# A change to a kernel

A Trainium2 kernel in Tile for eight cores. Each change is traced through the code before it is run; then its result is given, and at the end why.

## The inputs

From the reference program:

~~~python
kernel_name = 'mk_conv_seq_d1_conv_nchw256_40551f'
~~~

The reference program's inputs, by name, type and shape, before any split over the cores:

~~~text
x: bfloat16 [16, 256, 96, 96]
L0_conv_prototypes: bfloat16 [1, 16, 256]
L0_conv_pos_embed: bfloat16 [1, 256, 64, 64]
L0_conv_q_w: bfloat16 [256, 256]
L0_conv_q_b: bfloat16 [256]
L0_conv_k_w: bfloat16 [256, 256]
L0_conv_k_b: bfloat16 [256]
L0_conv_v_w: bfloat16 [256, 256]
L0_conv_v_b: bfloat16 [256]
L0_conv_out_w: bfloat16 [256, 256]
L0_conv_out_b: bfloat16 [256]
L0_conv_dw_w: bfloat16 [256, 1, 3, 3]
L0_conv_bn_g: bfloat16 [256]
L0_conv_bn_b: bfloat16 [256]
L0_conv_bn_mean: bfloat16 [256]
L0_conv_bn_var: bfloat16 [256]
L0_conv_gn_g: bfloat16 [256]
L0_conv_gn_b: bfloat16 [256]
~~~

## The kernel

This version passes the check below.

~~~python
import numpy as np
import ml_dtypes
import concourse.bass as bass
from concourse import mybir
from concourse.expressions_rust import smax, smin
from concourse.libnrt import PhysicalAddress
from concourse.replica_groups import get_dma_mask_from_physical, logical_to_physical_core_id
BF = mybir.dt.bfloat16
F32 = mybir.dt.float32
ACT = mybir.ActivationFunctionType
ALU = mybir.AluOpType
AX = mybir.AxisListType
ET = mybir.EngineType
NCORES = 8
B, C, H, W, P = 16, 256, 96, 96, 16
HW = H * W
NA = 2
SR = H // NCORES
SP_ = SR * W
NS = 4
EPS = 1e-5
SCALE = C ** -0.5
def input_shard_spec():
    return {}
def _consts():
    ident = np.eye(128, dtype=np.float32)
    s0 = np.zeros((128, 98), np.float32)
    s1 = np.zeros((128, 98), np.float32)
    for w in range(96):
        s0[w, w + 1] = 1
        s1[w, w] = 1
    u6 = np.zeros((128, 96), np.float32)
    for w in range(96):
        k, r = divmod(w, 3)
        for j, v in {0: ((2 * k - 1, 1), (2 * k, 5)), 1: ((2 * k, 3), (2 * k + 1, 3)),
                     2: ((2 * k + 1, 5), (2 * k + 2, 1))}[r]:
            u6[min(max(j, 0), 63), w] += v
    e = np.zeros((128, 2, 192), np.float32)
    mo = np.zeros((128, 2), np.float32)
    for j in range(2):
        for r in range(4):
            dy = r - j
            for p in range(P):
                if 0 <= dy <= 2:
                    e[dy * 3 + 0, j, r * 16 + p] = 1
                    e[dy * 3 + 1, j, 64 + r * 16 + p] = 1
                    e[dy * 3 + 2, j, 128 + r * 16 + p] = 1
                if dy == 1:
                    mo[64 + r * 16 + p, j] = 1
    cb = np.concatenate([ident, s0, s1, u6, e.reshape(128, 384)], axis=1).astype(ml_dtypes.bfloat16)
    blk = np.kron(np.eye(4, dtype=np.float32), np.ones((32, 32), np.float32)) / (32.0 * HW)
    cf = np.concatenate([blk, mo], axis=1).astype(np.float32)
    m = np.ones((8, 14), np.float32)
    m[0, 0] = 0
    m[7, 13] = 0
    return cb, cf, m
def kernel(tc, ins, outs):
    nc = tc.nc
    out = outs[0]
    x = ins["x"]
    I = {k[len("L0_conv_"):]: v for k, v in ins.items() if k.startswith("L0_conv_")}
    cbn, cfn, mn = _consts()
    cb_d = nc.inline_tensor(cbn, name="cst_b")
    cf_d = nc.inline_tensor(cfn, name="cst_f")
    m_d = nc.inline_tensor(mn, name="cst_m")
    from contextlib import ExitStack
    with ExitStack() as es:
        sb = es.enter_context(tc.sbuf_pool(name="sb", bufs=1))
        wk = es.enter_context(tc.sbuf_pool(name="wk", bufs=2))
        pcv = es.enter_context(tc.psum_pool(name="pcv", bufs=2))
        py = es.enter_context(tc.psum_pool(name="py", bufs=2))
        pm = es.enter_context(tc.psum_pool(name="pm", bufs=2))
        pid = nc.sync.partition_id()
        slots = [sb.tile([128, HW], BF, name=f"slot{k}") for k in range(NS)]
        xB = [sb.tile([128, 2, HW], BF, name=f"xB{j}") for j in range(2)]
        xA = [sb.tile([128, 2, 14, W], BF, name=f"xA{b}") for b in range(NA)]
        stx = [sb.tile([128, 4], F32, name=f"stx{b}") for b in range(NA)]
        rst = [sb.tile([128, 8, 4], F32, name=f"rst{b}") for b in range(NA)]
        plm = sb.tile([96, SR * 16], BF, name="plm")
        PLB = sb.tile([96, 8, SR * 16], BF, name="PLB")
        cb = sb.tile([128, cbn.shape[1]], BF, name="cb")
        cf = sb.tile([128, cfn.shape[1]], F32, name="cf")
        mA = sb.tile([96, 14], F32, name="mA")
        prot = sb.tile([16, C], BF, name="prot")
        kw = sb.tile([128, 2, C], BF, name="kw")
        qw = sb.tile([128, 2, C + 1], BF, name="qw")
        vw = sb.tile([128, 2, C], BF, name="vw")
        ow = sb.tile([128, 2, C], BF, name="ow")
        dwr = sb.tile([128, 2, 9], BF, name="dwr")
        obr = sb.tile([1, C], BF, name="obr")
        posA = sb.tile([128, 2, 10, 64], BF, name="posA")
        names = ["k_b", "v_b", "bn_g", "bn_b", "bn_mean", "bn_var", "gn_g", "gn_b"]
        vc = sb.tile([128, len(names), 2], BF, name="vc")
        ident, S0, S1, U6 = cb[:, 0:128], cb[0:96, 128:226], cb[0:96, 226:324], cb[0:64, 324:420]
        E = [cb[0:9, 420 + 192 * j:612 + 192 * j] for j in range(2)]
        blk, mo = cf[:, 0:128], [cf[:, 128 + j:129 + j] for j in range(2)]
        xr = x.rearrange("b (h p) r w -> b p h r w", p=128)
        posr = I["pos_embed"].rearrange("o (h p) i j -> (o p) h i j", p=128)
        w2 = lambda n: I[n].rearrange("(h p) e -> p h e", p=128)
        v2 = lambda n: I[n].rearrange("(h p) -> p h", p=128)
        nc.sync.dma_start(out=prot[:], in_=I["prototypes"][0])
        nc.sync.dma_start(out=kw[:], in_=w2("k_w"))
        nc.sync.dma_start(out=qw[:, :, 0:C], in_=w2("q_w"))
        nc.scalar.dma_start(out=cb[:], in_=cb_d[:, :])
        with nc.allow_non_contiguous_dma("vectors"):
            nc.gpsimd.dma_start(out=qw[:, :, C], in_=v2("q_b"))
            for i, n in enumerate(names):
                nc.gpsimd.dma_start(out=vc[:, i, :], in_=v2(n))
            nc.gpsimd.dma_start(out=obr[:], in_=I["out_b"].rearrange("(o c) -> o c", o=1))
            nc.scalar.dma_start(out=dwr[:], in_=I["dw_w"].rearrange("(h p) o a b -> p h (o a b)", p=128))
        def load_strip(b):
            top = smax(pid * SR - 1, 0)
            bot = smin(pid * SR + SR, H - 1)
            nc.sync.dma_start(out=xA[b][:, :, 1:13, :], in_=xr[b][:, :, bass.ds(pid * SR, SR), :])
            nc.sync.dma_start(out=xA[b][:, :, 0:1, :], in_=xr[b][:, :, bass.ds(top, 1), :])
            nc.sync.dma_start(out=xA[b][:, :, 13:14, :], in_=xr[b][:, :, bass.ds(bot, 1), :])
        nc.sync.dma_start(out=posA[:, :, 1:9, :], in_=posr[:, :, bass.ds(pid * 8, 8), :])
        nc.sync.dma_start(out=posA[:, :, 0:1, :], in_=posr[:, :, bass.ds(smax(pid * 8 - 1, 0), 1), :])
        nc.sync.dma_start(out=posA[:, :, 9:10, :], in_=posr[:, :, bass.ds(smin(pid * 8 + 8, 63), 1), :])
        load_strip(0)
        nc.scalar.dma_start(out=vw[:], in_=w2("v_w"))
        nc.scalar.dma_start(out=ow[:], in_=w2("out_w"))
        nc.scalar.dma_start(out=cf[:], in_=cf_d[:, :])
        nc.sync.dma_start(out=mA[:], in_=m_d[bass.ds(pid, 1), :].broadcast_to([96, 14]))
        load_strip(1)
        for j in range(2):
            for hf in range(2):
                eng = nc.gpsimd if j == 0 else nc.vector
                eng.memset(xB[j][:, hf, :].bitcast(F32), 0.0)
        for j in range(2):
            bsrc = xr.rearrange("b p h r w -> b p h (r w)")[bass.ds(smin(pid * 2 + j, B - 1), 1)]
            for q in range(4):
                cs = slice(q * 24 * W, (q + 1) * 24 * W)
                nc.sync.dma_start(out=xB[j][:, :, cs], in_=bsrc[0][:, :, cs] if False else bsrc[:, :, :, cs].rearrange("o p h f -> (o p) h f"),
                                  cond=pid > 0)
        def rsqrt(v, n, tag):
            I32 = mybir.dt.int32
            y = wk.tile([128, n], F32, name="ry" + tag)
            t = wk.tile([128, n], F32, name="rt" + tag)
            nc.vector.tensor_scalar(out=y[:].bitcast(I32), in0=v.bitcast(I32), scalar1=1, scalar2=None, op0=ALU.arith_shift_right)
            nc.vector.tensor_scalar(out=y[:].bitcast(I32), in0=y[:].bitcast(I32), scalar1=-1.0, scalar2=float(0x5F3759DF), op0=ALU.mult, op1=ALU.add)
            for _ in range(3):
                nc.vector.tensor_tensor(out=t[:], in0=y[:], in1=y[:], op=ALU.mult)
                nc.vector.scalar_tensor_tensor(out=t[:], in0=t[:], scalar=-0.5, in1=v, op0=ALU.mult, op1=ALU.mult)
                nc.vector.scalar_tensor_tensor(out=y[:], in0=t[:], scalar=1.5, in1=y[:], op0=ALU.add, op1=ALU.mult)
            return y
        ones = sb.tile([1, 128], BF, name="ones")
        nc.vector.memset(ones[:], 1.0)
        kb_bc = sb.tile([128, 2, 16], BF, name="kb_bc")
        vb_bc = sb.tile([128, 2, 128], BF, name="vb_bc")
        for h in range(2):
            nc.vector.tensor_copy(out=kb_bc[:, h, :], in_=vc[:, 0, h:h + 1].broadcast_to([128, 16]))
            nc.vector.tensor_copy(out=vb_bc[:, h, :], in_=vc[:, 1, h:h + 1].broadcast_to([128, 128]))
        protT = sb.tile([128, 2, 16], BF, name="protT")
        for h in range(2):
            t = pm.tile([128, 16], BF, name="pm")
            nc.tensor.transpose(t[:], prot[:, h * 128:(h + 1) * 128], ident[0:16, 0:16])
            nc.vector.tensor_copy(out=protT[:, h, :], in_=t[:])
        Msb = sb.tile([128, 2, C + 1], BF, name="Msb")
        for h in range(2):
            t = pm.tile([128, C + 1], F32, name="pm")
            for d in range(2):
                nc.tensor.matmul(t[:], lhsT=kw[:, d, h * 128:(h + 1) * 128], rhs=qw[:, d, :], start=d == 0, stop=d == 1)
            nc.vector.tensor_copy(out=Msb[:, h, :], in_=t[:])
        AT = sb.tile([128, 2, 16], BF, name="AT")
        a0 = sb.tile([1, 16], BF, name="a0")
        for h in range(3):
            n, cs = (128, slice(h * 128, (h + 1) * 128)) if h < 2 else (1, slice(C, C + 1))
            t = pm.tile([128, 16], F32, name="pm")
            for d in range(2):
                nc.tensor.matmul(t[0:n, :], lhsT=Msb[:, d, cs], rhs=protT[:, d, :], start=d == 0, stop=False)
            for d in range(2):
                nc.tensor.matmul(t[0:n, :], lhsT=qw[:, d, cs], rhs=kb_bc[:, d, :], start=False, stop=d == 1)
            nc.vector.tensor_scalar(out=AT[:, h, :] if h < 2 else a0[:], in0=t[0:n, :], scalar1=SCALE, scalar2=None, op0=ALU.mult)
        t = pm.tile([64, 10, 16], F32, name="pm")
        for i in range(10):
            for h in range(2):
                nc.tensor.matmul(t[:, i, :], lhsT=posA[:, h, i, :], rhs=AT[:, h, :], start=h == 0, stop=False)
            nc.tensor.matmul(t[:, i, :], lhsT=ones[:, 0:64], rhs=a0[:], start=False, stop=True)
        GA = sb.tile([64, 160], BF, name="GA")
        nc.vector.tensor_copy(out=GA[:], in_=t[:].rearrange("p i q -> p (i q)"))
        t = pm.tile([96, 160], F32, name="pm")
        nc.tensor.matmul(t[:], lhsT=U6, rhs=GA[:], start=True, stop=True)
        t6 = sb.tile([96, 5, 2, 16], F32, name="t6")
        nc.vector.tensor_scalar(out=t6[:].rearrange("p a b q -> p (a b q)"), in0=t[:], scalar1=1.0 / 36, scalar2=None, op0=ALU.mult)
        t3 = sb.tile([96, 4, 16], F32, name="t3")
        nc.vector.tensor_scalar(out=t3[:], in0=t6[:, 1:5, 0, :], scalar1=3.0, scalar2=None, op0=ALU.mult)
        PLA = sb.tile([96, 15, 16], F32, name="PLA")
        plv = PLA[:].rearrange("p (k r) q -> p k r q", r=3)
        nc.vector.scalar_tensor_tensor(out=plv[:, :, 0, :], in0=t6[:, :, 0, :], scalar=5.0, in1=t6[:, :, 1, :], op0=ALU.mult, op1=ALU.add)
        nc.vector.scalar_tensor_tensor(out=plv[:, :, 1, :], in0=t6[:, :, 1, :], scalar=5.0, in1=t6[:, :, 0, :], op0=ALU.mult, op1=ALU.add)
        nc.vector.scalar_tensor_tensor(out=plv[:, 0:4, 2, :], in0=t6[:, 0:4, 1, :], scalar=3.0, in1=t3[:], op0=ALU.mult, op1=ALU.add)
        nc.vector.tensor_copy(out=plm[:], in_=PLA[:, 1:13, :].rearrange("p r q -> p (r q)"))
        owT = sb.tile([128, 2, C], BF, name="owT")
        for d in range(2):
            t = pm.tile([128, 2, 128], BF, name="pm")
            for c in range(2):
                nc.tensor.transpose(t[:, c, :], ow[:, c, d * 128:(d + 1) * 128], ident)
            nc.scalar.copy(out=owT[:, d, :], in_=t[:].rearrange("p c q -> p (c q)"))
        M2 = sb.tile([128, 2, C], BF, name="M2")
        for h in range(2):
            t = pm.tile([128, C], F32, name="pm")
            for d in range(2):
                nc.tensor.matmul(t[:], lhsT=vw[:, d, h * 128:(h + 1) * 128], rhs=owT[:, d, :], start=d == 0, stop=d == 1)
            nc.scalar.copy(out=M2[:, h, :], in_=t[:])
        t = pm.tile([128, C], F32, name="pm")
        protR = sb.tile([128, 2, 8, 16], BF, name="protR")
        for h in range(2):
            nc.vector.tensor_copy(out=protR[:, h], in_=protT[:, h:h + 1, :].broadcast_to([128, 8, 16]))
        for d in range(2):
            nc.tensor.matmul(t[:], lhsT=protR[:, d].rearrange("p a q -> p (a q)"), rhs=M2[:, d, :], start=d == 0, stop=False)
        for d in range(2):
            nc.tensor.matmul(t[:], lhsT=vb_bc[:, d, :], rhs=owT[:, d, :], start=False, stop=False)
        nc.tensor.matmul(t[:], lhsT=ones[:], rhs=obr[:], start=False, stop=True)
        VR = sb.tile([128, C], F32, name="VR")
        nc.vector.tensor_copy(out=VR[:], in_=t[:])
        vf = sb.tile([128, len(names), 2], F32, name="vf")
        nc.vector.tensor_copy(out=vf[:], in_=vc[:])
        inv = sb.tile([128, 2], F32, name="inv")
        beta = sb.tile([128, 2], F32, name="beta")
        nc.vector.tensor_scalar(out=inv[:], in0=vf[:, 5, :], scalar1=EPS, scalar2=None, op0=ALU.add)
        nc.vector.tensor_tensor(out=inv[:], in0=rsqrt(inv[:], 2, "2")[:], in1=vf[:, 2, :], op=ALU.mult)
        nc.vector.tensor_tensor(out=beta[:], in0=inv[:], in1=vf[:, 4, :], op=ALU.mult)
        nc.vector.tensor_tensor(out=beta[:], in0=vf[:, 3, :], in1=beta[:], op=ALU.subtract)
        dws = sb.tile([128, 2, 9], BF, name="dws")
        dwT = sb.tile([9, C], BF, name="dwT")
        for h in range(2):
            nc.vector.tensor_scalar(out=dws[:, h, :], in0=dwr[:, h, :], scalar1=inv[:, h:h + 1], scalar2=None, op0=ALU.mult)
            t = pm.tile([9, 128], BF, name="pm")
            nc.tensor.transpose(t[:], dws[:, h, :], ident)
            nc.vector.tensor_copy(out=dwT[:, h * 128:(h + 1) * 128], in_=t[:])
        W1, W2, WO = [], [], []
        for j in range(2):
            w1 = sb.tile([128, C], BF, name=f"w1_{j}")
            wo2 = sb.tile([128, C], BF, name=f"w2_{j}")
            t = pm.tile([128, 2, C], F32, name="pm")
            nc.tensor.matmul(t[:, 0, :], lhsT=E[j][:, 0:128], rhs=dwT[:], start=True, stop=True)
            nc.tensor.matmul(t[0:64, 1, :], lhsT=E[j][:, 128:192], rhs=dwT[:], start=True, stop=True)
            nc.vector.tensor_tensor(out=w1[:], in0=t[:, 0, :], in1=VR[:], op=ALU.mult)
            nc.vector.tensor_tensor(out=wo2[0:64, :], in0=t[0:64, 1, :], in1=VR[0:64, :], op=ALU.mult)
            nc.vector.tensor_scalar(out=wo2[64:128, :], in0=VR[64:128, :], scalar1=mo[j][64:128, :], scalar2=None, op0=ALU.mult)
            W1.append(w1)
            W2.append(wo2)
        def softmax(xt, rows, pl, attn_out, mask=None):
            n = len(rows)
            lg = pm.tile([96, n, 16], F32, name="pm")
            for r in range(n):
                for h in range(2):
                    nc.tensor.matmul(lg[:, r, :], lhsT=rows[r][h], rhs=AT[:, h, :], start=h == 0, stop=h == 1)
            L = wk.tile([96, 24, 16], F32, name="L")
            s = wk.tile([96, 24], F32, name="s")
            nc.vector.tensor_tensor(out=L[:, 0:n], in0=lg[:], in1=pl, op=ALU.add)
            nc.vector.tensor_reduce(out=s[:, 0:n], in_=L[:, 0:n], axis=AX.X, op=ALU.max)
            nc.vector.tensor_tensor(out=L[:, 0:n], in0=L[:, 0:n], in1=s[:, 0:n].unsqueeze(2).broadcast_to([96, n, 16]), op=ALU.subtract)
            nc.scalar.activation(out=L[:, 0:n], in_=L[:, 0:n], func=ACT.Exp)
            r_ = wk.tile([96, 24], F32, name="rr")
            nc.vector.tensor_reduce(out=r_[:, 0:n], in_=L[:, 0:n], axis=AX.X, op=ALU.add)
            nc.vector.reciprocal(out=r_[:, 0:n], in_=r_[:, 0:n])
            if mask is not None:
                nc.vector.tensor_tensor(out=r_[:, 0:n], in0=r_[:, 0:n], in1=mask, op=ALU.mult)
            nc.vector.tensor_tensor(out=attn_out, in0=L[:, 0:n], in1=r_[:, 0:n].unsqueeze(2).broadcast_to([96, n, 16]), op=ALU.mult)
        def im2col(attn, im, g0, ng):
            t = pm.tile([128, ng, 98], F32, name="pm")
            for g in range(ng):
                a = attn[:, 2 * (g0 + g):2 * (g0 + g) + 4, :].rearrange("p r q -> p (r q)")
                nc.tensor.matmul(t[0:64, g, :], lhsT=a, rhs=S0, start=True, stop=True)
                nc.tensor.matmul(t[64:128, g, :], lhsT=a, rhs=S1, start=True, stop=True)
            nc.scalar.copy(out=im[:, g0:g0 + ng, :], in_=t[:])
        def conv(im, h, xv, g0, ng, sums, si):
            hs = slice(h * 128, (h + 1) * 128)
            n = ng * W
            cv = pcv.tile([128, 2, 512], F32, name="cv")
            yps = []
            for j in range(2):
                yp = py.tile([128, 512], F32, name="yp")
                yps.append(yp)
                i0 = im[:, g0:g0 + ng, 0:96]
                nc.tensor.matmul(cv[:, j, 0:n], lhsT=W1[j][:, hs], rhs=i0, start=True, stop=False)
                nc.tensor.matmul(yp[:, 0:n], lhsT=ident, rhs=xv[:, g0:g0 + ng, j, :], start=True, stop=False)
                nc.tensor.matmul(cv[:, j, 0:n], lhsT=W2[j][0:64, hs], rhs=im[0:64, g0:g0 + ng, 2:98], start=False, stop=True)
                nc.tensor.matmul(yp[:, 0:n], lhsT=W2[j][64:128, hs], rhs=im[64:128, g0:g0 + ng, 0:96], start=False, stop=True)
            g = wk.tile([128, 2, 384], BF, name="g")
            nc.scalar.activation(out=g[:, :, 0:n], in_=cv[:, :, 0:n], func=ACT.Gelu, bias=beta[:, h:h + 1])
            for j in range(2):
                nc.vector.scalar_tensor_tensor(
                    out=xv[:, g0:g0 + ng, j, :], in0=yps[j][:, 0:n].rearrange("p (g w) -> p g w", w=W), scalar=1.0,
                    in1=g[:, j, 0:n].rearrange("p (g w) -> p g w", w=W), op0=ALU.mult, op1=ALU.add,
                    accum_out=sums[:, si + j:si + j + 1])
        def affine(tot, h):
            sc = wk.tile([128, 4], F32, name="sc")
            nc.vector.tensor_copy(out=sc[:, 0:2], in_=tot)
            nc.vector.scalar_tensor_tensor(out=sc[:, 2:3], in0=sc[:, 0:1], scalar=sc[:, 0:1], in1=sc[:, 1:2], op0=ALU.mult, op1=ALU.subtract)
            nc.vector.tensor_scalar(out=sc[:, 2:3], in0=sc[:, 2:3], scalar1=-1.0, scalar2=0.0, op0=ALU.mult, op1=ALU.max)
            nc.vector.tensor_scalar(out=sc[:, 2:3], in0=sc[:, 2:3], scalar1=EPS, scalar2=None, op0=ALU.add)
            nc.vector.tensor_tensor(out=sc[:, 2:3], in0=rsqrt(sc[:, 2:3], 1, "1")[:], in1=vf[:, 6, h:h + 1], op=ALU.mult)
            nc.vector.tensor_tensor(out=sc[:, 3:4], in0=sc[:, 0:1], in1=sc[:, 2:3], op=ALU.mult)
            nc.vector.tensor_tensor(out=sc[:, 3:4], in0=vf[:, 7, h:h + 1], in1=sc[:, 3:4], op=ALU.subtract)
            return sc
        junk = sb.tile([128, 24 * W], BF, name="junk")
        yA = [xA[b][:, :, 1:13, :].rearrange("p h r w -> p h (r w)") for b in range(NA)]
        nsem = NS + 1 + 1 + NA + 7 * 2 * NA
        grp = [list(range(8))]
        with tc.collective(replica_groups=grp, shared_outs=[PLB[:], *(r[:] for r in rst), *(s[:] for s in slots)], sems=nsem) as cc:
            s_pl, s_credit = cc.sems[0], cc.sems[1]
            s_st = cc.sems[2:2 + NA]
            s_slot = cc.sems[2 + NA:2 + NA + NS]
            s_a = cc.sems[2 + NA + NS:]
            inc = cc.remote_dma_broadcast_einops(PLB[:], plm[:], remote_sem=s_pl, repeat="R p f -> S p R f")
            cc.wait_inc(s_pl, inc, acquire=[PLB[:]])
            attnA, imA, sumA = [], [], []
            for b in range(NA):
                at = sb.tile([96, 14, 16], BF, name=f"attnA{b}")
                softmax(xA[b], [[xA[b][:, h, r, :] for h in range(2)] for r in range(14)], PLA[:, 0:14, :], at[:], mask=mA[:])
                attnA.append(at)
            for b in range(NA):
                im = sb.tile([128, 6, 98], BF, name=f"imA{b}")
                im2col(attnA[b], im, 0, 3)
                im2col(attnA[b], im, 3, 3)
                sums = sb.tile([128, 8], F32, name=f"sumA{b}")
                for h in range(2):
                    xv = xA[b][:, h, 1:13, :].rearrange("p (g j) w -> p g j w", j=2)
                    for q in range(2):
                        conv(im, h, xv, 3 * q, 3, sums, h * 4 + q * 2)
                    nc.scalar.activation(out=junk[:, 0:SP_], in_=xA[b][:, h, 1:13, :].rearrange("p r w -> p (r w)"), func=ACT.Square,
                                         accum_out=stx[b][:, 2 * h + 1:2 * h + 2])
                    nc.vector.tensor_reduce(out=stx[b][:, 2 * h:2 * h + 1], in_=sums[:, 4 * h:4 * h + 4], axis=AX.X, op=ALU.add)
            def finish_strip(b):
                tot = wk.tile([128, 4], F32, name="tot")
                nc.vector.tensor_reduce(out=tot[:], in_=rst[b][:].rearrange("p r k -> p k r"), axis=AX.X, op=ALU.add)
                t = pm.tile([128, 4], F32, name="pm")
                nc.tensor.matmul(t[:], lhsT=blk, rhs=tot[:], start=True, stop=True)
                for h in range(2):
                    sc = affine(t[:, 2 * h:2 * h + 2], h)
                    nc.vector.tensor_scalar(out=yA[b][:, h, :], in0=yA[b][:, h, :],
                                            scalar1=sc[:, 2:3], scalar2=sc[:, 3:4], op0=ALU.mult, op1=ALU.add)
            outr = out.rearrange("b (h p) r w -> b h p (r w)", p=128)
            def route(arm, to):
                src = arm.pa.phys
                dst = logical_to_physical_core_id(arm.logical - arm.logical % 8 + to)
                pa = PhysicalAddress.from_phys(dst, node_id=arm.node_id_4)
                return dict(pid=pa.pnc, routing_id=pa.rid), get_dma_mask_from_physical(src % 128, dst)
            def mask_from(arm, frm):
                src = logical_to_physical_core_id(arm.logical - arm.logical % 8 + frm)
                return get_dma_mask_from_physical(src, arm.pa.phys % 128)
            def arm_strip(arm, b):
                rank = arm.logical % 8
                if rank:
                    to, m = route(arm, 0)
                    for h in range(2):
                        cc.remote_dma(slots[(2 * b + h) % NS][:, rank * SP_:(rank + 1) * SP_], yA[b][:, h, :],
                                      remote_sem=s_a[(b * 2 + h) * 7 + rank - 1], dma_engine_mask=m, **to)
                else:
                    for r in range(8):
                        for h in range(2):
                            k = (2 * b + h) % NS
                            cs = slice(r * SP_, (r + 1) * SP_)
                            if r == 0:
                                src = yA[b][:, h, :]
                            else:
                                src = slots[k][:, cs]
                                cc.wait_inc(s_a[(b * 2 + h) * 7 + r - 1], mask_from(arm, r).bit_count(), acquire=[src])
                            nc.sync.dma_start(out=outr[b, h][:, cs], in_=src)
            units = [(j, h, s) for j in range(2) for h in range(2) for s in range(1, 8)]
            def arm_units(arm, us):
                rank = arm.logical % 8
                if rank:
                    to, m = route(arm, 0)
                    for u in us:
                        j, h, s = units[u]
                        if s != rank:
                            continue
                        cc.wait_inc(s_credit, 1, block_collective=True)
                        cc.remote_dma(slots[u % NS][:], xB[j][:, h, :], remote_sem=s_slot[u % NS], dma_engine_mask=m, **to)
                else:
                    for u in us:
                        j, h, s = units[u]
                        to, m = route(arm, s)
                        cc.remote_sem_update(s_credit, dma_engine_mask=m & -m, release=[slots[u % NS][:]], **to)
                        cc.wait_inc(s_slot[u % NS], mask_from(arm, s).bit_count(), acquire=[slots[u % NS][:]])
                        nc.sync.dma_start(out=outr[NA + 2 * (s - 1) + j, h], in_=slots[u % NS][:])
            def stats_send(b):
                inc = cc.remote_dma_broadcast_einops(rst[b][:], stx[b][:], remote_sem=s_st[b], repeat="R p f -> S p R f")
                cc.wait_inc(s_st[b], inc, acquire=[rst[b][:]])
            stats_send(0)
            finish_strip(0)
            for arm in tc.SwitchCoreId([ET.Pool, ET.SP]):
                arm_strip(arm, 0)
            stats_send(1)
            finish_strip(1)
            for j in range(2):
                at = sb.tile([96, 98, 16], BF, name="attnB")
                nc.vector.memset(at[:, 0:1, :], 0.0)
                nc.vector.memset(at[:, 97:98, :], 0.0)
                im = sb.tile([128, 48, 98], BF, name="imB")
                pl = PLB[:].rearrange("p a (r q) -> p (a r) q", q=16)
                for q in range(4):
                    rows = [[xB[j][:, h, r * W:(r + 1) * W] for h in range(2)] for r in range(24 * q, 24 * q + 24)]
                    softmax(xB[j], rows, pl[:, 24 * q:24 * q + 24, :], at[:, 1 + 24 * q:25 + 24 * q, :])
                for g in range(12):
                    im2col(at, im, 4 * g, 4)
                for h in range(2):
                    sums = wk.tile([128, 24], F32, name="sums")
                    sq = wk.tile([128, 4], F32, name="sq")
                    st2 = wk.tile([128, 2], F32, name="st2")
                    xv = xB[j][:, h, :].rearrange("p (g j w) -> p g j w", j=2, w=W)
                    for q in range(4):
                        for g in range(3):
                            conv(im, h, xv, 4 * (3 * q + g), 4, sums, 2 * (3 * q + g))
                        nc.scalar.activation(out=junk[:], in_=xB[j][:, h, q * 24 * W:(q + 1) * 24 * W], func=ACT.Square,
                                             accum_out=sq[:, q:q + 1])
                    nc.vector.tensor_reduce(out=st2[:, 0:1], in_=sums[:], axis=AX.X, op=ALU.add)
                    nc.vector.tensor_reduce(out=st2[:, 1:2], in_=sq[:], axis=AX.X, op=ALU.add)
                    t = pm.tile([128, 2], F32, name="pm")
                    nc.tensor.matmul(t[:], lhsT=blk, rhs=st2[:], start=True, stop=True)
                    sc = affine(t[:], h)
                    nc.vector.tensor_scalar(out=xB[j][:, h, :], in0=xB[j][:, h, :], scalar1=sc[:, 2:3], scalar2=sc[:, 3:4],
                                            op0=ALU.mult, op1=ALU.add)
            for arm in tc.SwitchCoreId([ET.Pool, ET.SP]):
                arm_strip(arm, 1)
                arm_units(arm, range(28))
~~~

## The check

Each version is built for the chip and then run in the instruction-level simulator with its race detector on. The run must end, and the outputs must be finite and agree with the reference within bounds. A version can fail by a data race, a semaphore race, a deadlock, NaN or inf, wrong values, a read of memory that it has not written, or a refusal by the build. The simulator fills memory that was never written with NaN and refuses most reads of bytes that still belong to an earlier tile. Tile gives a tile its slot at its first write; tiles of one tag take their slots in the order in which the code first writes them, while other ready work may be reordered; a deadlock over slots is found when the kernel is built.

## Change 1, to the kernel above

~~~diff
--- before.py
+++ after.py
@@ -17,7 +17,8 @@
 NA = 2
 SR = H // NCORES
 SP_ = SR * W
-NS = 4
+NS = 8
+UQ = HW // 2
 EPS = 1e-5
 SCALE = C ** -0.5
 def input_shard_spec():
@@ -35,7 +36,7 @@
         for j, v in {0: ((2 * k - 1, 1), (2 * k, 5)), 1: ((2 * k, 3), (2 * k + 1, 3)),
                      2: ((2 * k + 1, 5), (2 * k + 2, 1))}[r]:
             u6[min(max(j, 0), 63), w] += v
-    e = np.zeros((128, 2, 192), np.float32)
+    e = np.zeros((128, 2, 256), np.float32)
     mo = np.zeros((128, 2), np.float32)
     for j in range(2):
         for r in range(4):
@@ -47,7 +48,7 @@
                     e[dy * 3 + 2, j, 128 + r * 16 + p] = 1
                 if dy == 1:
                     mo[64 + r * 16 + p, j] = 1
-    cb = np.concatenate([ident, s0, s1, u6, e.reshape(128, 384)], axis=1).astype(ml_dtypes.bfloat16)
+    cb = np.concatenate([ident, s0, s1, u6, e.reshape(128, 512)], axis=1).astype(ml_dtypes.bfloat16)
     blk = np.kron(np.eye(4, dtype=np.float32), np.ones((32, 32), np.float32)) / (32.0 * HW)
     cf = np.concatenate([blk, mo], axis=1).astype(np.float32)
     m = np.ones((8, 14), np.float32)
@@ -71,7 +72,7 @@
         py = es.enter_context(tc.psum_pool(name="py", bufs=2))
         pm = es.enter_context(tc.psum_pool(name="pm", bufs=2))
         pid = nc.sync.partition_id()
-        slots = [sb.tile([128, HW], BF, name=f"slot{k}") for k in range(NS)]
+        slots = [sb.tile([128, UQ], BF, name=f"slot{k}") for k in range(NS)]
         xB = [sb.tile([128, 2, HW], BF, name=f"xB{j}") for j in range(2)]
         xA = [sb.tile([128, 2, 14, W], BF, name=f"xA{b}") for b in range(NA)]
         stx = [sb.tile([128, 4], F32, name=f"stx{b}") for b in range(NA)]
@@ -92,7 +93,7 @@
         names = ["k_b", "v_b", "bn_g", "bn_b", "bn_mean", "bn_var", "gn_g", "gn_b"]
         vc = sb.tile([128, len(names), 2], BF, name="vc")
         ident, S0, S1, U6 = cb[:, 0:128], cb[0:96, 128:226], cb[0:96, 226:324], cb[0:64, 324:420]
-        E = [cb[0:9, 420 + 192 * j:612 + 192 * j] for j in range(2)]
+        E = [cb[0:9, 420 + 256 * j:676 + 256 * j] for j in range(2)]
         blk, mo = cf[:, 0:128], [cf[:, 128 + j:129 + j] for j in range(2)]
         xr = x.rearrange("b (h p) r w -> b p h r w", p=128)
         posr = I["pos_embed"].rearrange("o (h p) i j -> (o p) h i j", p=128)
@@ -114,25 +115,26 @@
             nc.sync.dma_start(out=xA[b][:, :, 1:13, :], in_=xr[b][:, :, bass.ds(pid * SR, SR), :])
             nc.sync.dma_start(out=xA[b][:, :, 0:1, :], in_=xr[b][:, :, bass.ds(top, 1), :])
             nc.sync.dma_start(out=xA[b][:, :, 13:14, :], in_=xr[b][:, :, bass.ds(bot, 1), :])
+        load_strip(0)
         nc.sync.dma_start(out=posA[:, :, 1:9, :], in_=posr[:, :, bass.ds(pid * 8, 8), :])
         nc.sync.dma_start(out=posA[:, :, 0:1, :], in_=posr[:, :, bass.ds(smax(pid * 8 - 1, 0), 1), :])
         nc.sync.dma_start(out=posA[:, :, 9:10, :], in_=posr[:, :, bass.ds(smin(pid * 8 + 8, 63), 1), :])
-        load_strip(0)
         nc.scalar.dma_start(out=vw[:], in_=w2("v_w"))
         nc.scalar.dma_start(out=ow[:], in_=w2("out_w"))
         nc.scalar.dma_start(out=cf[:], in_=cf_d[:, :])
         nc.sync.dma_start(out=mA[:], in_=m_d[bass.ds(pid, 1), :].broadcast_to([96, 14]))
         load_strip(1)
+        zc = sb.tile([128, 1], F32, name="zc")
+        nc.vector.memset(zc[:], 0.0)
+        nc.gpsimd.memset(xB[1][:, 0, :].bitcast(F32), 0.0)
+        nc.scalar.copy(out=xB[1][:, 1, :].bitcast(F32), in_=zc[:].broadcast_to([128, HW // 2]))
         for j in range(2):
-            for hf in range(2):
-                eng = nc.gpsimd if j == 0 else nc.vector
-                eng.memset(xB[j][:, hf, :].bitcast(F32), 0.0)
-        for j in range(2):
-            bsrc = xr.rearrange("b p h r w -> b p h (r w)")[bass.ds(smin(pid * 2 + j, B - 1), 1)]
+            bid = pid + NA if j == 0 else smin(pid + (NA + 7), B - 1)
+            bsrc = xr.rearrange("b p h r w -> b p h (r w)")[bass.ds(bid, 1)]
+            kw_ = {} if j == 0 else dict(cond=pid > 0)
             for q in range(4):
                 cs = slice(q * 24 * W, (q + 1) * 24 * W)
-                nc.sync.dma_start(out=xB[j][:, :, cs], in_=bsrc[0][:, :, cs] if False else bsrc[:, :, :, cs].rearrange("o p h f -> (o p) h f"),
-                                  cond=pid > 0)
+                nc.sync.dma_start(out=xB[j][:, :, cs], in_=bsrc[:, :, :, cs].rearrange("o p h f -> (o p) h f"), **kw_)
         def rsqrt(v, n, tag):
             I32 = mybir.dt.int32
             y = wk.tile([128, n], F32, name="ry" + tag)
@@ -232,15 +234,17 @@
         W1, W2, WO = [], [], []
         for j in range(2):
             w1 = sb.tile([128, C], BF, name=f"w1_{j}")
-            wo2 = sb.tile([128, C], BF, name=f"w2_{j}")
+            w2_ = sb.tile([128, C], BF, name=f"w2_{j}")
+            wo = sb.tile([128, C], BF, name=f"wo_{j}")
             t = pm.tile([128, 2, C], F32, name="pm")
             nc.tensor.matmul(t[:, 0, :], lhsT=E[j][:, 0:128], rhs=dwT[:], start=True, stop=True)
-            nc.tensor.matmul(t[0:64, 1, :], lhsT=E[j][:, 128:192], rhs=dwT[:], start=True, stop=True)
+            nc.tensor.matmul(t[:, 1, :], lhsT=E[j][:, 128:256], rhs=dwT[:], start=True, stop=True)
             nc.vector.tensor_tensor(out=w1[:], in0=t[:, 0, :], in1=VR[:], op=ALU.mult)
-            nc.vector.tensor_tensor(out=wo2[0:64, :], in0=t[0:64, 1, :], in1=VR[0:64, :], op=ALU.mult)
-            nc.vector.tensor_scalar(out=wo2[64:128, :], in0=VR[64:128, :], scalar1=mo[j][64:128, :], scalar2=None, op0=ALU.mult)
+            nc.vector.tensor_tensor(out=w2_[:], in0=t[:, 1, :], in1=VR[:], op=ALU.mult)
+            nc.scalar.activation(out=wo[:], in_=VR[:], func=ACT.Copy, scale=mo[j])
             W1.append(w1)
-            W2.append(wo2)
+            W2.append(w2_)
+            WO.append(wo)
         def softmax(xt, rows, pl, attn_out, mask=None):
             n = len(rows)
             lg = pm.tile([96, n, 16], F32, name="pm")
@@ -277,8 +281,8 @@
                 i0 = im[:, g0:g0 + ng, 0:96]
                 nc.tensor.matmul(cv[:, j, 0:n], lhsT=W1[j][:, hs], rhs=i0, start=True, stop=False)
                 nc.tensor.matmul(yp[:, 0:n], lhsT=ident, rhs=xv[:, g0:g0 + ng, j, :], start=True, stop=False)
-                nc.tensor.matmul(cv[:, j, 0:n], lhsT=W2[j][0:64, hs], rhs=im[0:64, g0:g0 + ng, 2:98], start=False, stop=True)
-                nc.tensor.matmul(yp[:, 0:n], lhsT=W2[j][64:128, hs], rhs=im[64:128, g0:g0 + ng, 0:96], start=False, stop=True)
+                nc.tensor.matmul(cv[:, j, 0:n], lhsT=W2[j][:, hs], rhs=im[:, g0:g0 + ng, 2:98], start=False, stop=True)
+                nc.tensor.matmul(yp[:, 0:n], lhsT=WO[j][:, hs], rhs=i0, start=False, stop=True)
             g = wk.tile([128, 2, 384], BF, name="g")
             nc.scalar.activation(out=g[:, :, 0:n], in_=cv[:, :, 0:n], func=ACT.Gelu, bias=beta[:, h:h + 1])
             for j in range(2):
@@ -286,15 +290,21 @@
                     out=xv[:, g0:g0 + ng, j, :], in0=yps[j][:, 0:n].rearrange("p (g w) -> p g w", w=W), scalar=1.0,
                     in1=g[:, j, 0:n].rearrange("p (g w) -> p g w", w=W), op0=ALU.mult, op1=ALU.add,
                     accum_out=sums[:, si + j:si + j + 1])
-        def affine(tot, h):
-            sc = wk.tile([128, 4], F32, name="sc")
-            nc.vector.tensor_copy(out=sc[:, 0:2], in_=tot)
-            nc.vector.scalar_tensor_tensor(out=sc[:, 2:3], in0=sc[:, 0:1], scalar=sc[:, 0:1], in1=sc[:, 1:2], op0=ALU.mult, op1=ALU.subtract)
-            nc.vector.tensor_scalar(out=sc[:, 2:3], in0=sc[:, 2:3], scalar1=-1.0, scalar2=0.0, op0=ALU.mult, op1=ALU.max)
-            nc.vector.tensor_scalar(out=sc[:, 2:3], in0=sc[:, 2:3], scalar1=EPS, scalar2=None, op0=ALU.add)
-            nc.vector.tensor_tensor(out=sc[:, 2:3], in0=rsqrt(sc[:, 2:3], 1, "1")[:], in1=vf[:, 6, h:h + 1], op=ALU.mult)
-            nc.vector.tensor_tensor(out=sc[:, 3:4], in0=sc[:, 0:1], in1=sc[:, 2:3], op=ALU.mult)
-            nc.vector.tensor_tensor(out=sc[:, 3:4], in0=vf[:, 7, h:h + 1], in1=sc[:, 3:4], op=ALU.subtract)
+        def affine(mean, msq, hs, n, pool_pow):
+            sc = wk.tile([128, 4, 2], F32, name="sc")
+            m, v, a, b_ = (sc[:, k, 0:n] for k in range(4))
+            nc.vector.tensor_copy(out=m, in_=mean)
+            nc.vector.tensor_tensor(out=v, in0=m, in1=m, op=ALU.mult)
+            nc.vector.tensor_tensor(out=v, in0=msq, in1=v, op=ALU.subtract)
+            nc.vector.tensor_scalar(out=v, in0=v, scalar1=0.0, scalar2=EPS, op0=ALU.max, op1=ALU.add)
+            if pool_pow:
+                nc.gpsimd.tensor_scalar(out=a, in0=v, scalar1=-0.5, scalar2=None, op0=ALU.pow)
+                r = a
+            else:
+                r = rsqrt(v, n, str(n))[:]
+            nc.vector.tensor_tensor(out=a, in0=r, in1=vf[:, 6, hs], op=ALU.mult)
+            nc.vector.tensor_tensor(out=b_, in0=m, in1=a, op=ALU.mult)
+            nc.vector.tensor_tensor(out=b_, in0=vf[:, 7, hs], in1=b_, op=ALU.subtract)
             return sc
         junk = sb.tile([128, 24 * W], BF, name="junk")
         yA = [xA[b][:, :, 1:13, :].rearrange("p h r w -> p h (r w)") for b in range(NA)]
@@ -329,10 +339,11 @@
                 nc.vector.tensor_reduce(out=tot[:], in_=rst[b][:].rearrange("p r k -> p k r"), axis=AX.X, op=ALU.add)
                 t = pm.tile([128, 4], F32, name="pm")
                 nc.tensor.matmul(t[:], lhsT=blk, rhs=tot[:], start=True, stop=True)
+                tv = t[:].rearrange("p (h k) -> p h k", k=2)
+                sc = affine(tv[:, :, 0], tv[:, :, 1], slice(0, 2), 2, True)
                 for h in range(2):
-                    sc = affine(t[:, 2 * h:2 * h + 2], h)
                     nc.vector.tensor_scalar(out=yA[b][:, h, :], in0=yA[b][:, h, :],
-                                            scalar1=sc[:, 2:3], scalar2=sc[:, 3:4], op0=ALU.mult, op1=ALU.add)
+                                            scalar1=sc[:, 2, h:h + 1], scalar2=sc[:, 3, h:h + 1], op0=ALU.mult, op1=ALU.add)
             outr = out.rearrange("b (h p) r w -> b h p (r w)", p=128)
             def route(arm, to):
                 src = arm.pa.phys
@@ -342,42 +353,48 @@
             def mask_from(arm, frm):
                 src = logical_to_physical_core_id(arm.logical - arm.logical % 8 + frm)
                 return get_dma_mask_from_physical(src, arm.pa.phys % 128)
+            def landing(b, h, r):
+                return slots[(2 * b + h) * 2 + r // 4][:, (r % 4) * SP_:(r % 4 + 1) * SP_]
             def arm_strip(arm, b):
                 rank = arm.logical % 8
                 if rank:
                     to, m = route(arm, 0)
                     for h in range(2):
-                        cc.remote_dma(slots[(2 * b + h) % NS][:, rank * SP_:(rank + 1) * SP_], yA[b][:, h, :],
+                        cc.remote_dma(landing(b, h, rank), yA[b][:, h, :],
                                       remote_sem=s_a[(b * 2 + h) * 7 + rank - 1], dma_engine_mask=m, **to)
                 else:
-                    for r in range(8):
-                        for h in range(2):
-                            k = (2 * b + h) % NS
-                            cs = slice(r * SP_, (r + 1) * SP_)
+                    for h in range(2):
+                        for r in range(8):
                             if r == 0:
                                 src = yA[b][:, h, :]
                             else:
-                                src = slots[k][:, cs]
+                                src = landing(b, h, r)
                                 cc.wait_inc(s_a[(b * 2 + h) * 7 + r - 1], mask_from(arm, r).bit_count(), acquire=[src])
-                            nc.sync.dma_start(out=outr[b, h][:, cs], in_=src)
-            units = [(j, h, s) for j in range(2) for h in range(2) for s in range(1, 8)]
-            def arm_units(arm, us):
+                            nc.sync.dma_start(out=outr[b, h][:, r * SP_:(r + 1) * SP_], in_=src)
+            units = [(0, h, s, q) for h in range(2) for s in (0, 1, 4, 2, 6, 3, 5, 7) for q in range(2)]
+            units += [(1, h, s, q) for h in range(2) for s in (1, 4, 2, 6, 3, 5) for q in range(2)]
+            remote = [u for u in units if u[2]]
+            def arm_units(arm):
                 rank = arm.logical % 8
                 if rank:
                     to, m = route(arm, 0)
-                    for u in us:
-                        j, h, s = units[u]
+                    for v, (j, h, s, q) in enumerate(remote):
                         if s != rank:
                             continue
                         cc.wait_inc(s_credit, 1, block_collective=True)
-                        cc.remote_dma(slots[u % NS][:], xB[j][:, h, :], remote_sem=s_slot[u % NS], dma_engine_mask=m, **to)
+                        cc.remote_dma(slots[v % NS][:], xB[j][:, h, q * UQ:(q + 1) * UQ], remote_sem=s_slot[v % NS], dma_engine_mask=m, **to)
                 else:
-                    for u in us:
-                        j, h, s = units[u]
-                        to, m = route(arm, s)
-                        cc.remote_sem_update(s_credit, dma_engine_mask=m & -m, release=[slots[u % NS][:]], **to)
-                        cc.wait_inc(s_slot[u % NS], mask_from(arm, s).bit_count(), acquire=[slots[u % NS][:]])
-                        nc.sync.dma_start(out=outr[NA + 2 * (s - 1) + j, h], in_=slots[u % NS][:])
+                    v = 0
+                    for j, h, s, q in units:
+                        src = xB[j][:, h, q * UQ:(q + 1) * UQ]
+                        if s:
+                            to, m = route(arm, s)
+                            src = slots[v % NS][:]
+                            cc.remote_sem_update(s_credit, dma_engine_mask=m & -m, release=[src], **to)
+                            cc.wait_inc(s_slot[v % NS], mask_from(arm, s).bit_count(), acquire=[src])
+                            v += 1
+                        bid = s + (NA if j == 0 else NA + 7)
+                        nc.sync.dma_start(out=outr[bid, h][:, q * UQ:(q + 1) * UQ], in_=src)
             def stats_send(b):
                 inc = cc.remote_dma_broadcast_einops(rst[b][:], stx[b][:], remote_sem=s_st[b], repeat="R p f -> S p R f")
                 cc.wait_inc(s_st[b], inc, acquire=[rst[b][:]])
@@ -412,9 +429,11 @@
                     nc.vector.tensor_reduce(out=st2[:, 1:2], in_=sq[:], axis=AX.X, op=ALU.add)
                     t = pm.tile([128, 2], F32, name="pm")
                     nc.tensor.matmul(t[:], lhsT=blk, rhs=st2[:], start=True, stop=True)
-                    sc = affine(t[:], h)
-                    nc.vector.tensor_scalar(out=xB[j][:, h, :], in0=xB[j][:, h, :], scalar1=sc[:, 2:3], scalar2=sc[:, 3:4],
-                                            op0=ALU.mult, op1=ALU.add)
+                    sc = affine(t[:, 0:1], t[:, 1:2], slice(h, h + 1), 1, False)
+                    for q in range(2):
+                        cs = slice(q * UQ, (q + 1) * UQ)
+                        nc.vector.tensor_scalar(out=xB[j][:, h, cs], in0=xB[j][:, h, cs], scalar1=sc[:, 2, 0:1], scalar2=sc[:, 3, 0:1],
+                                                op0=ALU.mult, op1=ALU.add)
             for arm in tc.SwitchCoreId([ET.Pool, ET.SP]):
                 arm_strip(arm, 1)
-                arm_units(arm, range(28))
+                arm_units(arm)
~~~

### Trace

1. The hunks, in diff order.
 - `NS = 8`, `UQ = HW // 2`: eight slots of 4608 columns instead of four of 9216.
 - `e` grows to 256 columns per j, `cb` to 932 columns, and the `E` slices move.
 - `load_strip(0)` moves earlier. `zc` is new; zeroing covers `xB[1]` only, by GpSimd and ScalarE.
 - Batch ids become `pid + NA` and `smin(pid + (NA + 7), B - 1)`; `cond` stays for j=1 only.
 - `w2_` and the new `wo_{j}` replace the combined tile, and the conv matmuls contract over 128 rows.
 - `affine` takes mean and mean square, with a GpSimd `pow` path.
 - `landing` maps strips to half slots; the store loop becomes h-major.
 - `units` become half images; `remote` numbers the sent ones; the last affine is split in halves.

2. Constants. The widths 128+98+98+96 give 420, and 512 more gives 932. `E[0]` is 420:676 and `E[1]` is 676:932, which ends on the last column. Columns 192 to 255 of `e` stay zero, so `t[64:128, 1, :]` is zero and `w2_` rows 64:128 are finite zeros. `t` is 2·256·4 = 2048 bytes, one bank. The second start clears bits, not data, and the first group is already complete, so `w1` reads a good product.

3. Conv operands. Does the full-row `im[:, g0:g0 + ng, 2:98]` read unwritten columns? `im2col` writes all 98 columns on partitions 0:64 with `S0` and 64:128 with `S1`, and columns 96 and 97 under `S1` receive zeros. `wo` is `VR` scaled per partition by `mo[j]`, nonzero only on the centre rows 64 and up, so `WO` times `i0` equals the former half-row product. ScalarE takes a [128,1] pointer scale over SBUF; the Trainium skill's ScalarE page gives scale as a pointer operand.

4. Loads. j=0 gives batches 2 to 9 on ranks 0 to 7. j=1 gives 10 to 15 on ranks 1 to 6; rank 7 clamps 16 to 15 and computes a copy that is never sent. Rank 0 skips j=1 by `cond`. Is its `xB[1]` defined? GpSimd zeroes half 0 and `nc.scalar.copy` writes 4608 fp32 words into half 1, which is all 9216 bf16 columns. `zc` is set first, and the later DMA is a tracked write after write. `xB[0]` needs no zeroing, since four unconditional quarters cover it.

5. Affine. `tv` splits [sum, square] per h, matching the `stx` columns 2h and 2h+1. The variance is `msq - m*m`, clamped at 0, plus 1e-5, so `pow` -0.5 sees a positive value. `v` and `a` are in SBUF, so GpSimd touches no PSUM. Each VectorE instruction has at most one PSUM input. The image path gives n=1, using `ry1`/`rt1` as before. Results in `sc[:, 2, h:h+1]` and `sc[:, 3, h:h+1]` are [128,1] scalars.

6. Space, with 32-byte rounding. Slots and xB: 147456. xA: 10752. stx, rst, plm, PLB: 3776. cb, cf, mA: 2496. prot, kw, qw, vw, ow: 4640. dwr, obr, posA, vc: 3168. zc, ones, kb, vb, protT, Msb, AT, a0: 2080. GA, t6, t3, PLA: 2176. owT, M2, protR, VR: 3584. vf, inv, beta, dws, dwT: 704. The six weights: 3072. junk: 4608. attnA, imA, sumA: 3328. attnB, imB: 12544. This makes 204384. `wk` holds 3616 × 2 = 7232. The total is 211616 against about 208 KiB, leaving about 1,200 bytes. It fits unless something unprinted takes more.

7. Strip landings. b=0,h=0,r=1 goes to slot 0 columns 1152:2304. b=0,h=1,r=4 goes to slot 3 columns 0:1152. b=1,h=1,r=7 goes to slot 7 columns 3456:4608. Sender and receiver call the same function, so addresses agree, and no slot is shared between the two strips. Semaphore indices (b·2+h)·7+r-1 run 0 to 27; `nsem` is 8+2+2+28 = 40, and `s_a` starts at 12. Each has one sender and one wait, so the h-major order changes nothing.

8. Units. j=0 gives 2·8·2 = 32 units, 28 of them remote; j=1 gives 24. So v runs 0 to 51. Both sides enumerate the same order: v=0 is (0,0,1,0) in slot 0, v=8 is (0,0,3,0) in slot 0 again, v=51 is (1,1,5,1) in slot 3. The credit for v=8 carries `release=[src]` on slot 0, hence it follows the store of v=0, which follows that wait. Two senders of one `s_slot` are therefore ordered. For v=0 the release also waits for the strip store from slot 0.

9. Credits. Units v=0 and v=1 both go to rank 1, whereas formerly one rank's units were seven apart with four slots. Can both increments of `s_credit` stand before the first `cc.wait_inc(s_credit, 1, block_collective=True)`? If core 0's `wait_inc` holds the queue, credit 1 follows arrival of unit 0 and never overlaps. If it holds only users of `src`, both credits may be out. They then leave one queue in order, through the same single engine `m & -m`, and the skill's DMA page calls the semaphore increment a strongly ordered write. The first increment would then meet the first wait, and slots 0 and 1 would both be free. How the detector treats such a pair is not printed, so this remains a risk, not a finding.

10. Termination and coverage. Rank 7 gets no j=1 credits and sends nothing there. Every rank's waits match core 0's credits one for one, in one order. Local units with s=0 read finished `xB[0]` halves. Stores cover batches 0 and 1 by strips, 2 to 9, and 10 to 15, both h and both halves.

11. Weighing. No certain fault appears. The riskiest new access is the back-to-back credit pair of step 9, closed by `dma_engine_mask=m & -m` and the order on core 0; next come the about 1,200 spare bytes. The forecast is a pass, with a semaphore race the likeliest failure.

Verdict before the run: it passes the check (chance of passing: 64 in 100).

### Result

The version was refused by the build.

~~~text
AssertionError: tensor_scalar on nc.gpsimd: op0=pow and op1=bypass must each be one of bypass, add, subtract, mult, max, min, is_equal, is_gt, is_ge, is_le, is_lt, the Pool engine's TENSOR_SCALAR op set (neuron-cc: NCC_IXCG966 "Instruction engine check failed (Pool)"; a bit-vector op pair is a Vector-engine-only form there, NCC_IBIR766). not_equal and the bit-vector ops run on nc.vector.tensor_scalar; divide, pow, mod and abs_max on neither engine's tensor_scalar
~~~

## Trying a fix

The message refuses a `tensor_scalar` on `nc.gpsimd` whose `op0=pow` lies outside the Pool engine's set, and adds that neither engine's `tensor_scalar` takes `pow`. Only one line asks for it: the change put `nc.gpsimd.tensor_scalar(out=a, in0=v, scalar1=-0.5, scalar2=None, op0=ALU.pow)` into `affine`. `finish_strip` reaches that line by passing `True` for `pool_pow`; the image path passes `False` and takes `rsqrt`. Step 5 checked the sign of the operand and its memory, not whether the engine has the operation. A repair has to supply v to the power -0.5 without a `tensor_scalar` `pow`. Moving the call to VectorE would be refused too. The kernel's own `rsqrt` accepts n columns, so both paths can use it, and the strip still treats both h in one call. No other printed line uses `pow`.

~~~diff
--- before.py
+++ after.py
@@ -291,5 +291,5 @@
                     in1=g[:, j, 0:n].rearrange("p (g w) -> p g w", w=W), op0=ALU.mult, op1=ALU.add,
                     accum_out=sums[:, si + j:si + j + 1])
-        def affine(mean, msq, hs, n, pool_pow):
+        def affine(mean, msq, hs, n):
             sc = wk.tile([128, 4, 2], F32, name="sc")
             m, v, a, b_ = (sc[:, k, 0:n] for k in range(4))
@@ -298,9 +298,5 @@
             nc.vector.tensor_tensor(out=v, in0=msq, in1=v, op=ALU.subtract)
             nc.vector.tensor_scalar(out=v, in0=v, scalar1=0.0, scalar2=EPS, op0=ALU.max, op1=ALU.add)
-            if pool_pow:
-                nc.gpsimd.tensor_scalar(out=a, in0=v, scalar1=-0.5, scalar2=None, op0=ALU.pow)
-                r = a
-            else:
-                r = rsqrt(v, n, str(n))[:]
+            r = rsqrt(v, n, str(n))[:]
             nc.vector.tensor_tensor(out=a, in0=r, in1=vf[:, 6, hs], op=ALU.mult)
             nc.vector.tensor_tensor(out=b_, in0=m, in1=a, op=ALU.mult)
@@ -341,5 +337,5 @@
                 nc.tensor.matmul(t[:], lhsT=blk, rhs=tot[:], start=True, stop=True)
                 tv = t[:].rearrange("p (h k) -> p h k", k=2)
-                sc = affine(tv[:, :, 0], tv[:, :, 1], slice(0, 2), 2, True)
+                sc = affine(tv[:, :, 0], tv[:, :, 1], slice(0, 2), 2)
                 for h in range(2):
                     nc.vector.tensor_scalar(out=yA[b][:, h, :], in0=yA[b][:, h, :],
@@ -430,5 +426,5 @@
                     t = pm.tile([128, 2], F32, name="pm")
                     nc.tensor.matmul(t[:], lhsT=blk, rhs=st2[:], start=True, stop=True)
-                    sc = affine(t[:, 0:1], t[:, 1:2], slice(h, h + 1), 1, False)
+                    sc = affine(t[:, 0:1], t[:, 1:2], slice(h, h + 1), 1)
                     for q in range(2):
                         cs = slice(q * UQ, (q + 1) * UQ)
~~~

The refused instruction is gone, and `rsqrt` with n=2 reuses the tags `ry2` and `rt2` that `inv` already takes, so no space is added. The variance stays positive and three Newton steps served before. The risk lies in a fault that the refusal hid: the credits for v=0 and v=1 both go to rank 1, and nothing in core 0's releases orders the second after rank 1's first wait. A semaphore race on `s_credit` is about as likely as a pass. Chance of passing: 45 in 100.

The patched version failed with a semaphore race.

~~~text
concourse.bass_interp.WorkerRaceCondition: Worker process crashed during simulation: 5 (exit code 1)
Worker 5 raised bass_rust.SemaphoreRace: Pool (I-37248) waits for semaphore $102 collective_1_88 >= 1, which can be met by core 0 (I-5153) (incremented it to 1) and also by core 0 (I-5156) (incremented it to 2): on hardware the wait may pass after either.
~~~

### A second try, on top of the first

The `pow` fault is gone; the pair it hid, the one step 9 weighed, now shows. Rank 4's Pool wait for at least 1 can be met by core 0's increment to 1 or to 2. Rank 4 stands for v=2 and v=3, in slots 2 and 3. Their releases follow the strip stores from those slots, so nothing puts the second credit after rank 4's first wait; nor does the check take a later write of a ring as ordered behind an earlier one. The adjacent `for q in range(2)` halves set this off. A repair needs a semaphore per half: one half's next credit to a rank is then 12 or 14 units on, behind credit v+8, which follows the store of v. Putting q outermost leaves gaps of 6 or 7, under eight slots.

~~~diff
--- before.py
+++ after.py
@@ -305,11 +305,11 @@
         junk = sb.tile([128, 24 * W], BF, name="junk")
         yA = [xA[b][:, :, 1:13, :].rearrange("p h r w -> p h (r w)") for b in range(NA)]
-        nsem = NS + 1 + 1 + NA + 7 * 2 * NA
+        nsem = NS + 1 + 2 + NA + 7 * 2 * NA
         grp = [list(range(8))]
         with tc.collective(replica_groups=grp, shared_outs=[PLB[:], *(r[:] for r in rst), *(s[:] for s in slots)], sems=nsem) as cc:
-            s_pl, s_credit = cc.sems[0], cc.sems[1]
-            s_st = cc.sems[2:2 + NA]
-            s_slot = cc.sems[2 + NA:2 + NA + NS]
-            s_a = cc.sems[2 + NA + NS:]
+            s_pl, s_credit = cc.sems[0], cc.sems[1:3]
+            s_st = cc.sems[3:3 + NA]
+            s_slot = cc.sems[3 + NA:3 + NA + NS]
+            s_a = cc.sems[3 + NA + NS:]
             inc = cc.remote_dma_broadcast_einops(PLB[:], plm[:], remote_sem=s_pl, repeat="R p f -> S p R f")
             cc.wait_inc(s_pl, inc, acquire=[PLB[:]])
@@ -378,5 +378,5 @@
                         if s != rank:
                             continue
-                        cc.wait_inc(s_credit, 1, block_collective=True)
+                        cc.wait_inc(s_credit[q], 1, block_collective=True)
                         cc.remote_dma(slots[v % NS][:], xB[j][:, h, q * UQ:(q + 1) * UQ], remote_sem=s_slot[v % NS], dma_engine_mask=m, **to)
                 else:
@@ -387,5 +387,5 @@
                             to, m = route(arm, s)
                             src = slots[v % NS][:]
-                            cc.remote_sem_update(s_credit, dma_engine_mask=m & -m, release=[src], **to)
+                            cc.remote_sem_update(s_credit[q], dma_engine_mask=m & -m, release=[src], **to)
                             cc.wait_inc(s_slot[v % NS], mask_from(arm, s).bit_count(), acquire=[src])
                             v += 1
~~~

Each half's credits to a rank now meet their own semaphore, and the next one on it stands behind a credit that follows the store of the unit already sent. Sender and receiver both index by q, in the same order, so no wait lacks its credit. The count of semaphores rises from 40 to 41. What remains is whether core 0's Pool keeps its signals in program order, as the passing kernel already needed, and value faults not yet reached. Chance of passing: 77 in 100.

The patched version passed the check.

The run confirms both repairs together with 41 semaphores; the patched version was not run on a chip. The patch cures both faults. It gives up the `pool_pow` path, so the strip's root leaves GpSimd for `rsqrt` on VectorE, while h stays batched and units stay half images. The first try passed the build without `pow`; only the final run tested the split credits. A semaphore per half is one repair and not the only one, so "A repair needs a semaphore per half" was too strict: ordering one rank's second credit after the store of its first unit would also remove the race. That Pool keeps its signals in program order is relied on, not tested alone. The code shows no other place to mend.

## Why change 1 failed

Two rules decide the case. The first comes from the build's message: the op must be one that the engine's `tensor_scalar` has, whatever the operand's value or memory. Before the change `rsqrt` needed only a shift and multiply and add forms on VectorE.

The second is the rule for a wait for at least a count. Core 0's `cc.wait_inc` on `s_slot` executes nothing and within this arm holds only users of `src`, so a credit waits for its own slot's earlier stores and its place in the queue. The change gives one rank the credits v and v+1, in two slots, and credit v+1 waits for no store of unit v.

Before the change one rank's units lay seven apart over four slots. Credit u+4 followed the store of u, hence the rank's wait for u, and credit u+7 came behind credit u+4. With one semaphore per half, credit v+8 plays that part for credits 12 or 14 units on.

On a chip. The build refuses this version, so no program exists and nothing reaches a chip.

The trace in hindsight. Step 5 went wrong. It wrote "so `pow` -0.5 sees a positive value" and "`v` and `a` are in SBUF, so GpSimd touches no PSUM", but never asked whether Pool's `tensor_scalar` has `pow`. The printed first kernel gave a hint: it has no `ALU.pow`, and its `rsqrt` builds the root from a shift and three Newton steps. That does not prove the rule, but it marked a new op on a new engine that needed checking.

Step 9 picked the right pair and left it as "a risk, not a finding". The run of the first try made it a finding. Its argument that both credits leave through one engine "in order" does not help in the check: a later write of a ring is not taken as ordered after an earlier one, so the second increment is ordered after neither the first increment nor rank 1's first wait. That the first increment "would then meet the first wait" was therefore not assured. Step 11 was wrong to call the pair closed by `dma_engine_mask=m & -m` and the order on core 0, and wrong that "No certain fault appears".

Step 10's match of credits and waits by number and order holds, but it shows termination, not freedom from a race. The space sum of step 6 and the 52 remote units of step 8 recount correctly.

To carry over. When a change moves arithmetic to GpSimd, check the ALU op against that engine's op set for that exact instruction form, as well as the operand's memory and value range. When it splits a transfer, check that the second credit to one rank is still ordered after that rank's first wait, or after the increment which that wait counts. If it is ordered after neither, add such an order, or give each part its own semaphore and recount the gap against the number of slots.
